# Graph convolution layers on 206250 edges, with gathers, softmax and scatter-add

A Trainium2 kernel in raw Bass, and a series of changes to it. Each change is traced through the code, then its result is given.

`scatter_messages` runs 101 turns of 16 slots of 128 edges, handled as four groups of four slots. The sync engine loads `keys`, `win` and `feat`. The tensor engine spreads the keys over the partitions (`bcast`, PSUM banks 0 to 3), picks window rows with one-hot matrices (`pick_rows`, banks 4 and 5) and adds messages of one node (`join`, banks 6 and 7). The vector engine builds the one-hots and adds the features, the scalar engine applies Relu and empties `join`'s banks, and the GPSIMD engine scatters with an adding DMA into four partial tables. Counting semaphores order all of this, and several of them (`broadcast`, `message`, `spread`, `joined`, `copied`) start with a credit that stands for buffers free at the outset.

## The inputs

The reference program's inputs, by name, type and shape:

~~~text
x: float32 [6250, 64]
src: int32 [206250]
dst: int32 [206250]
edge_attr_16: float32 [206250, 16]
edge_attr_32: float32 [206250, 32]
edge_attr_64: float32 [206250, 64]
edge_type_8: int32 [206250]
L0_gnn_q1_w: float32 [64, 64]
L0_gnn_q1_b: float32 [64]
L0_gnn_k1_w: float32 [64, 64]
L0_gnn_k1_b: float32 [64]
L0_gnn_v1_w: float32 [64, 64]
L0_gnn_v1_b: float32 [64]
L0_gnn_e1_w: float32 [32, 64]
L0_gnn_s1_w: float32 [64, 64]
L0_gnn_s1_b: float32 [64]
L0_gnn_q2_w: float32 [64, 64]
L0_gnn_q2_b: float32 [64]
L0_gnn_k2_w: float32 [64, 64]
L0_gnn_k2_b: float32 [64]
L0_gnn_v2_w: float32 [64, 64]
L0_gnn_v2_b: float32 [64]
L0_gnn_e2_w: float32 [32, 64]
L0_gnn_s2_w: float32 [64, 64]
L0_gnn_s2_b: float32 [64]
L0_gnn_skip_w: float32 [128, 64]
L0_gnn_skip_b: float32 [64]
L1_gnn_basis: float32 [3, 4, 64, 64]
L1_gnn_comp: float32 [3, 8, 4]
L1_gnn_root: float32 [3, 64, 64]
L1_gnn_bias: float32 [3, 64]
L2_gnn_W1: float32 [64, 128]
L2_gnn_b1: float32 [128]
L2_gnn_ln_g: float32 [128]
L2_gnn_ln_b: float32 [128]
L2_gnn_W2: float32 [128, 64]
L2_gnn_b2: float32 [64]
L2_gnn_eps: float32 [1]
L3_gnn_W_l: float32 [64, 64]
L3_gnn_b_l: float32 [64]
L3_gnn_W_r: float32 [64, 64]
L3_gnn_W_e: float32 [16, 64]
L3_gnn_b_e: float32 [64]
~~~

## The kernel

This version passes the check below. Parts that the changes do not touch are left out, as marked.

~~~python
from contextlib import ExitStack, contextmanager
import concourse.bass as bass
from concourse import mybir
F32 = mybir.dt.float32
BF16 = mybir.dt.bfloat16
I32 = mybir.dt.int32
ALU = mybir.AluOpType
ACT = mybir.ActivationFunctionType
AX = mybir.AxisListType
P = 128
D = 64
N = 6250
E = 206250
SLOTS = 16
HALF = SLOTS // 2
GROUP = 4
GROUPS = SLOTS // GROUP
TURNS = -(-E // (P * SLOTS))
T = TURNS * SLOTS
ROW = SLOTS * P
NT = 50
NROWS = NT * P
CHUNKS = 16
CW = 404
NCOLS = CHUNKS * CW
RELS = 8
BASES = 4
LAYERS = 3
COPIES = 4
BIG = 3.0e38
EPS = 1e-5
NODE_SLOTS = 5
assert NROWS >= N + 1 + P and NCOLS >= N + P
WIDTHS = [
# ... lines 35 to 44 left out
WCOL = {}
# ... lines 46 to 49 left out
WTOTAL = _at
class Buffers:
    def __init__(self, nc, ctx):
        def sb(name, shape, dt):
            return ctx.enter_context(nc.sbuf_tensor(name, shape, dt))
# ... lines 55 to 75 left out
        self.psum = ctx.enter_context(nc.psum_tensor("psum", [P, 8, 512], F32))
    def w(self, name, rows=P):
        a, n = WCOL[name]
        return self.weights[0:rows, a:a + n]
# ... lines 80 to 83 left out
def stage(nc):
# ... lines 85 to 88 left out
    nc.all_engine_barrier()
def tiles_of(g):
    return range(g * GROUP, (g + 1) * GROUP)
def sems(nc, ctx, *names):
    return [nc.alloc_semaphore(name=f"{n}_{nc.next_id()}") for n in names]
def by_slot(columns):
    return columns[:, 0:T].rearrange("p (i u) -> p u i", u=SLOTS)
def load_inputs(nc, b, io):
    with stage(nc) as ctx:
# ... lines 98 to 102 left out
        def _(sp):
            sp.dma_start(b.weights[:, :], io["weights"]).then_inc(loaded, 16)
            sp.dma_start(b.acc[0:D, 0:LAYERS * BASES * D], io["basis"]).then_inc(loaded, 16)
            sp.dma_start(comp, io["comp"]).then_inc(loaded, 16)
            sp.dma_start(b.node_a[0:D + 1, :], io["x_t"]).then_inc(loaded, 16)
            sp.dma_start(b.x[:, :], io["x_rows"]).then_inc(loaded, 16)
            sp.dma_start(b.src_ids[:, :], io["src_lane"]).then_inc(loaded, 16)
            sp.dma_start(b.rel_ids[:, :], io["type_lane"]).then_inc(loaded, 16)
            sp.dma_start(b.window[:, :], io["window"]).then_inc(loaded, 16)
            sp.wait_ge(loaded, 128)
        @block.tensor
        def _(pe):
            pe.wait_ge(loaded, 128)
            for n in (1, 2):
                pe.matmul(b.psum[0:65, n, 0:32], lhsT=b.w(f"q{n}_t", D), rhs=b.w(f"e{n}_t", D),
                          start=True, stop=True).then_inc(folded, 1)
# ... lines 119 to 183 left out
def copy_lanes(dve, link, b, columns):
    for q in range(4):
        link(dve.tensor_copy(by_slot(columns)[:, 4 * q:4 * q + 4, :],
                             b.psum[:, q, :].rearrange("p (u e) -> p u e", e=P)[:, :, 0:TURNS]))
def edge_tables(nc, b, io, rows_dram):
    with stage(nc) as ctx:
        loaded, chain, ready, turned, carry_ready, carry_turned, stored = sems(
# ... lines 191 to 211 left out
        def _(sp):
            sp.dma_start(dst_i, io["dst_turn"]).then_inc(loaded, 16)
            sp.dma_start(kind_i, io["type_turn"]).then_inc(loaded, 16)
            sp.wait_ge(ready, 1)
            sp.dma_start(src_i, io["src_turn"]).then_inc(loaded, 16)
            sp.wait_ge(ready, 5)
            sp.dma_start(rows_dram[0].rearrange("(i e) -> i e", i=TURNS), rows_hi).then_inc(stored, 16)
            sp.dma_start(rows_dram[1].rearrange("(i e) -> i e", i=TURNS), rows_lo).then_inc(stored, 16)
            sp.wait_ge(stored, 32)
        @block.tensor
        def _(pe):
            lanes_from_turns(pe, b, this, ready, 1, turned)
            lanes_from_turns(pe, b, ahead, ready, 2, turned)
            carry_rows(pe, b, cols[:, 0], RELS, carry_ready, carry_turned, 0)
            carry_rows(pe, b, cols[:, 1], RELS, carry_ready, carry_turned, 1)
            lanes_from_turns(pe, b, total, ready, 4, turned)
        @block.vector
        def _(dve):
# ... lines 230 to 290 left out
            link(dve.memset(b.node_b[64:65, :], 1.0))
def node_rows(nc, b, source, weights, ncols, rows, table):
    with stage(nc) as ctx:
        staged, made, copied, gate = sems(nc, ctx, "nr_staged", "nr_made", "nr_copied", "nr_gate")
# ... lines 295 to 300 left out
        def _(act):
            with act.Fori(0, turns) as i:
                for u in range(NODE_SLOTS):
                    n = i * NODE_SLOTS + u
                    act.wait_ge(made, n + 1)
                    act.sem_inc(gate, 1)
                    act.copy(b.edge_t[0:rows, u * P:(u + 1) * P],
                             source[0:rows, bass.ds(n * P, P)]).then_inc(staged, 1)
        @block.tensor
        def _(pe):
            pe.sem_inc(made, NODE_SLOTS)
            with pe.Fori(0, turns) as i:
                for u in range(NODE_SLOTS):
                    n = i * NODE_SLOTS + u
                    pe.wait_ge(staged, n + 1)
                    pe.wait_ge(copied, n + 1)
                    pe.matmul(b.psum[:, u, 0:ncols], lhsT=b.edge_t[0:rows, u * P:(u + 1) * P],
                              rhs=weights, start=True, stop=True).then_inc(made, 1)
        @block.vector
        def _(dve):
            dve.sem_inc(copied, NODE_SLOTS)
            with dve.Fori(0, turns) as i:
                for u in range(NODE_SLOTS):
                    n = i * NODE_SLOTS + u
                    dve.wait_ge(made, NODE_SLOTS + n + 1)
                    dve.wait_ge(stored[u], 16 * i + 16)
                    dve.tensor_copy(out[:, u, :], b.psum[:, u, 0:ncols]).then_inc(copied, 1)
# ... lines 328 to 344 left out
        def _(pe):
            with pe.Fori(0, CHUNKS // 2) as i:
                for u in range(2):
                    pe.wait_ge(copied, 2 * i + u + 1)
                    pe.sem_inc(gate, 1)
                    pe.matmul(b.psum[0:96, u, 0:CW], lhsT=weights,
                              rhs=source[0:D + 1, bass.ds((2 * i + u) * CW, CW)],
                              start=True, stop=True).then_inc(made, 1)
        @block.scalar
        def _(act):
            act.sem_inc(copied, 2)
            with act.Fori(0, CHUNKS // 2) as i:
                for u in range(2):
                    act.wait_ge(made, 2 * i + u + 1)
                    act.sem_inc(gate, 1)
                    act.copy(b.query[0:96, bass.ds((2 * i + u) * CW, CW)],
                             b.psum[0:96, u, 0:CW]).then_inc(copied, 1)
def first_ids(act, b, index, ids):
    for g in range(GROUPS):
        mine = slice(g * GROUP, (g + 1) * GROUP)
        act.copy(b.ids[:, mine], index[:, mine]).then_inc(ids, 1)
def next_ids(act, b, index, ids, i, g):
    act.copy(b.ids[:, g * GROUP:(g + 1) * GROUP],
             index[:, bass.ds((i + 1) * SLOTS + g * GROUP, GROUP)]).then_inc(ids, 1)
def edge_scores(nc, b, io, table, values):
    with stage(nc) as ctx:
        ids, turned, keyed, scored, picked, gate, offs, kept = sems(
            nc, ctx, "sc_ids", "sc_turned", "sc_keyed", "sc_scored", "sc_picked", "sc_gate", "sc_offs", "sc_kept")
        got = sems(nc, ctx, *[f"sc_got{g}" for g in range(GROUPS)])
        spilled = sems(nc, ctx, "sc_spilled0", "sc_spilled1")
        feats = sems(nc, ctx, "sc_feats0", "sc_feats1")
        off16 = b.hot[:, 0, 0:SLOTS]
        score16 = b.hot[:, 0, SLOTS:2 * SLOTS]
        block = ctx.enter_context(nc.Block())
        @block.gpsimd
        def _(pool):
            with pool.Fori(0, TURNS) as i:
                for g in range(GROUPS):
# ... lines 383 to 387 left out
                    pool.sem_inc(gate, 1)
                    for u in tiles_of(g):
                        pool.indirect_dma_start(
                            out=b.ring[:, u, :], out_offset=None, in_=table,
                            in_offset=bass.IndirectOffsetOnAxis(ap=b.ids[:, u:u + 1], axis=0)).then_inc(got[g], 16)
        @block.sync
        def _(sp):
            for h in range(2):
                sp.sem_inc(spilled[h], 16)
            with sp.Fori(0, TURNS) as i:
                for h in range(2):
                    sp.wait_ge(scored, i * GROUPS + 2 * h + 2)
                    sp.dma_start(b.edge_t[D:D + 32, h * HALF * P:(h + 1) * HALF * P],
                                 io["ea32_t"][:, bass.ds(i * ROW + h * HALF * P, HALF * P)]).then_inc(feats[h], 16)
                    for g in (2 * h, 2 * h + 1):
                        sp.wait_ge(got[g], 16 * GROUP * (i + 1))
                    sp.dma_start(values[:, bass.ds(i * SLOTS + h * HALF, HALF), :],
                                 b.ring[:, h * HALF:(h + 1) * HALF, D:2 * D]).then_inc(spilled[h], 16)
            for h in range(2):
                sp.wait_ge(spilled[h], 16 * TURNS + 16)
        def turn_keys(pe, i, g):
            pe.wait_ge(got[g], 16 * GROUP * (i + 1))
            pe.wait_ge(keyed, i * GROUPS + g + 1)
            pe.sem_inc(gate, 1)
            for u in tiles_of(g):
                ins = pe.transpose(b.psum[0:D, g % 2, (u % GROUP) * P:(u % GROUP + 1) * P], b.ring[:, u, 0:D],
                                   b.ident())
            ins.then_inc(turned, 1)
        def score(pe, i, g, starts):
            pe.wait_ge(keyed, 2 + i * GROUPS + g + 1)
            if g % 2 == 0:
                pe.wait_ge(feats[g // 2], 16 * i + 16)
            pe.wait_ge(picked, i * GROUPS + g + 1)
            pe.sem_inc(gate, 1)
            for u in tiles_of(g):
                ins = pe.matmul(b.psum[:, 2 + g % 2, (u % GROUP) * P:(u % GROUP + 1) * P],
                                lhsT=b.edge_t[0:96, u * P:(u + 1) * P],
                                rhs=b.query[0:96, bass.ds(starts[u % GROUP], P)], start=True, stop=True)
            ins.then_inc(scored, 1)
        def pe_turn(pe, i, last):
            for g in range(GROUPS):
                starts = [pe.value_load(b.window[0:1, bass.ds(i * SLOTS + u, 1)], min_val=0, max_val=N)
                          for u in tiles_of(g)]
                if g + 1 < GROUPS:
                    turn_keys(pe, i, g + 1)
# ... lines 433 to 436 left out
        def _(pe):
            pe.sem_inc(turned, GROUPS)
            pe.sem_inc(scored, GROUPS)
            turn_keys(pe, 0, 0)
            with pe.Fori(0, TURNS - 1) as i:
                pe_turn(pe, i, False)
            pe_turn(pe, TURNS - 1, True)
# ... lines 444 to 455 left out
        def _(dve):
            dve.sem_inc(picked, 2)
            with dve.Fori(0, TURNS) as i:
                dve.tensor_copy(off16, b.dst_off[:, bass.ds(i * SLOTS, SLOTS)]).then_inc(offs, 1)
                dve.wait_ge(offs, i + 1)
                for g in range(GROUPS):
                    dve.wait_ge(scored, GROUPS + i * GROUPS + g + 1)
                    for u in tiles_of(g):
                        found = b.psum[:, 2 + g % 2, (u % GROUP) * P:(u % GROUP + 1) * P]
                        ins = dve.scalar_tensor_tensor(
# ... lines 466 to 471 left out
def softmax_parts(nc, b, io):
    with stage(nc) as ctx:
        loaded, chain, turned, ready, carry_ready, carry_turned, shifted, raised = sems(
            nc, ctx, "sm_loaded", "sm_chain", "sm_turned", "sm_ready", "sm_carry_ready", "sm_carry_turned",
            "sm_shifted", "sm_raised")
# ... lines 477 to 484 left out
        def _(sp):
            sp.dma_start(dst, io["dst_turn"]).then_inc(loaded, 16)
        @block.tensor
        def _(pe):
            for u in range(SLOTS):
                ins = pe.transpose(b.psum[0:TURNS, u // 4, (u % 4) * P:(u % 4 + 1) * P],
                                   by_slot(b.score)[:, u, :], b.ident())
            ins.then_inc(turned, 1)
            carry_rows(pe, b, cols[:, 0], 1, carry_ready, carry_turned, 0)
            carry_rows(pe, b, cols[:, 1], 1, carry_ready, carry_turned, 1)
            lanes_from_turns(pe, b, by_turn, raised, 1, turned)
        @block.scalar
        def _(act):
            act.wait_ge(shifted, 1)
            act.activation(by_turn, by_turn, ACT.Exp, scale=float(D) ** -0.5).then_inc(raised, 1)
# ... lines 500 to 531 left out
ATTEND, RELATE, AVERAGE = range(3)
SUM_ROWS = {ATTEND: 97, RELATE: 64, AVERAGE: 82}
def sum_edges(nc, b, io, what, source):
# ... lines 535 to 537 left out
    with stage(nc) as ctx:
        ids, hot, summed, added, gate, offs, cleared, extra, zeroed = sems(
            nc, ctx, "su_ids", "su_hot", "su_summed", "su_added", "su_gate", "su_offs", "su_cleared", "su_extra",
            "su_zeroed")
        got = sems(nc, ctx, *[f"su_got{g}" for g in range(GROUPS)]) if index is not None else None
        rows_in = sems(nc, ctx, "su_rows0", "su_rows1")
        off16, wt16 = b.ring_hot[:, 0:SLOTS], b.ring_hot[:, SLOTS:2 * SLOTS]
        feats16 = b.ring_hot[:, 2 * SLOTS:18 * SLOTS].rearrange("p (u f) -> p u f", u=SLOTS)
# ... lines 546 to 548 left out
        if index is not None:
            @block.gpsimd
            def _(pool):
                with pool.Fori(0, TURNS) as i:
                    for g in range(GROUPS):
                        pool.wait_ge(ids, i * GROUPS + g + 1)
                        pool.wait_ge(summed, i * GROUPS + g + 1)
                        pool.sem_inc(gate, 1)
                        for u in tiles_of(g):
                            pool.indirect_dma_start(
                                out=b.ring[:, u, 0:D], out_offset=None, in_=source,
                                in_offset=bass.IndirectOffsetOnAxis(ap=b.ids[:, u:u + 1], axis=0)
                            ).then_inc(got[g], 16)
            @block.scalar
            def _(act):
                first_ids(act, b, index, ids)
                with act.Fori(0, TURNS) as i:
                    for g in range(GROUPS):
                        act.wait_ge(summed, GROUPS + i * GROUPS + g + 1)
                        act.sem_inc(gate, 1)
                        next_ids(act, b, index, ids, i, g)
        if what != RELATE:
            @block.sync
            def _(sp):
                with sp.Fori(0, TURNS) as i:
                    for h in range(2):
                        half = slice(h * HALF, (h + 1) * HALF)
                        if what == ATTEND:
                            sp.wait_ge(summed, i * GROUPS + 2 * h + 2)
                            sp.dma_start(b.ring[:, half, 0:D],
                                         source[:, bass.ds(i * SLOTS + h * HALF, HALF), :]).then_inc(rows_in[h], 16)
                            sp.dma_start(b.ring[:, half, D:D + 32],
                                         io["ea32"][:, bass.ds(i * SLOTS + h * HALF, HALF), :]).then_inc(
                                             rows_in[h], 16)
                        else:
                            sp.wait_ge(extra, 2 * (2 * i + h) + 2)
                            sp.dma_start(feats16[:, half, :],
                                         io["ea16"][:, bass.ds(i * SLOTS + h * HALF, HALF), :]).then_inc(
                                             rows_in[h], 16)
        @block.tensor
        def _(pe):
            pe.sem_inc(summed, GROUPS)
            pe.wait_ge(zeroed, 1)
            with pe.Fori(0, TURNS) as i:
                for g in range(GROUPS):
                    away = [None] + [pe.value_load(b.window_gap[0:1, bass.ds(i * SLOTS + u, 1)],
                                                   min_val=0, max_val=(GROUP - 1) * P)
                                     for u in tiles_of(g)[1:]]
                    pe.wait_ge(added, i * GROUPS + g + 1)
                    bank = b.psum[0:rows, g % 2, :]
# ... lines 599 to 607 left out
                    pe.sem_inc(gate, 1)
                    for v, u in enumerate(tiles_of(g)):
                        place = bank[:, 0:P] if v == 0 else b.psum[0:rows, g % 2, bass.ds(away[v], P)]
                        ins = pe.matmul(place, lhsT=b.ring[:, u, 0:rows], rhs=hots[:, g % 2, v, :],
                                        start=False, stop=(v == GROUP - 1), skip_group_check=True)
                    ins.then_inc(summed, 1)
        def make_hots(dve, i, g):
            dve.wait_ge(summed, GROUPS - 2 + i * GROUPS + g + 1)
            for v, u in enumerate(tiles_of(g)):
                if weight is None:
                    ins = dve.tensor_scalar(hots[:, g % 2, v, :], b.w("iota"), off16[:, u:u + 1], None, ALU.is_equal)
# ... lines 619 to 629 left out
        def mark_last(dve, i, h):
            half = slice(h * HALF, (h + 1) * HALF)
            dve.wait_ge(rows_in[h], 16 * i + 16)
            dve.wait_ge(summed, i * GROUPS + 2 * h + 2)
            flag = b.is_last[:, bass.ds(i * SLOTS + h * HALF, HALF)].rearrange("p (u o) -> p u o", o=1)
            dve.tensor_tensor(b.ring[:, half, 65:81], feats16[:, half, :],
                              flag.broadcast_to([P, HALF, 16]), ALU.mult).then_inc(extra, 1)
            dve.tensor_copy(b.ring[:, half, 81:82], flag).then_inc(extra, 1)
        @block.vector
        def _(dve):
# ... lines 640 to 652 left out
            with dve.Fori(0, TURNS) as i:
                for g in range(GROUPS):
                    if what == AVERAGE and g % 2 == 0:
                        mark_last(dve, i, g // 2)
                    start = dve.value_load(b.window[0:1, bass.ds(i * SLOTS + g * GROUP, 1)], min_val=0, max_val=N)
                    if g + 1 < GROUPS:
                        make_hots(dve, i, g + 1)
# ... lines 660 to 667 left out
def divide_sums(nc, b, top, under, least, beside, relu, source, target):
    rows = top.shape[0]
    with stage(nc) as ctx:
        made, read, gate, step = sems(nc, ctx, "ds_made", "ds_read", "ds_gate", "ds_step")
        t = b.edge_t[0:D, 0:2 * CW].rearrange("p (u n) -> p u n", u=2)
        block = ctx.enter_context(nc.Block())
        @block.tensor
        def _(pe):
            with pe.Fori(0, CHUNKS // 2) as i:
                for u in range(2):
# ... lines 678 to 681 left out
                    pe.matmul(b.psum[0:D, 4 * u + 1, 0:CW], lhsT=under, rhs=b.acc[0:rows, at],
                              start=True, stop=True)
                    for k, (w, array, r) in enumerate(beside):
                        ins = pe.matmul(b.psum[0:D, 4 * u + 2, 0:CW], lhsT=w, rhs=array[0:r, at],
                                        start=(k == 0), stop=(k == len(beside) - 1))
# ... lines 687 to 706 left out
def add_root(nc, b, root, features):
    with stage(nc) as ctx:
        made, read, gate, step = sems(nc, ctx, "ar_made", "ar_read", "ar_gate", "ar_step")
        t = b.edge_t[0:D, 0:2 * CW].rearrange("p (u n) -> p u n", u=2)
        block = ctx.enter_context(nc.Block())
        @block.tensor
        def _(pe):
            with pe.Fori(0, CHUNKS // 2) as i:
                for u in range(2):
                    pe.wait_ge(read, 2 * i + u + 1)
                    pe.sem_inc(gate, 1)
                    pe.matmul(b.psum[0:D, u, 0:CW], lhsT=root, rhs=features[0:D + 1, bass.ds((2 * i + u) * CW, CW)],
                              start=True, stop=True).then_inc(made, 1)
# ... lines 720 to 731 left out
def add_rows(nc, b, parts, relu):
    with stage(nc) as ctx:
        staged, made, added, gate = sems(nc, ctx, "ad_staged", "ad_made", "ad_added", "ad_gate")
        held = b.edge_t[:, 0:2 * NODE_SLOTS * P].rearrange("p (k u n) -> p k u n", k=2, u=NODE_SLOTS)
        turns = NT // NODE_SLOTS
# ... lines 737 to 739 left out
        def _(act):
            with act.Fori(0, turns) as i:
                for u in range(NODE_SLOTS):
                    n = i * NODE_SLOTS + u
                    act.wait_ge(made, n + 1)
                    act.sem_inc(gate, 1)
                    for k, (array, rows, _) in enumerate(parts):
                        act.copy(held[0:rows, k, u, :], array[0:rows, bass.ds(n * P, P)]).then_inc(staged, 1)
        @block.tensor
        def _(pe):
            pe.sem_inc(made, NODE_SLOTS)
            with pe.Fori(0, turns) as i:
                for u in range(NODE_SLOTS):
                    n = i * NODE_SLOTS + u
                    pe.wait_ge(staged, m * n + m)
                    pe.wait_ge(added, n + 1)
                    for k, (_, rows, w) in enumerate(parts):
                        ins = pe.matmul(b.psum[:, u, 0:D], lhsT=held[0:rows, k, u, :], rhs=w,
                                        start=(k == 0), stop=(k == m - 1))
                    ins.then_inc(made, 1)
        @block.vector
        def _(dve):
            dve.sem_inc(added, NODE_SLOTS)
            with dve.Fori(0, turns) as i:
                for u in range(NODE_SLOTS):
                    n = i * NODE_SLOTS + u
                    dve.wait_ge(made, NODE_SLOTS + n + 1)
                    xt = b.x[:, bass.ds(n * D, D)]
                    dve.scalar_tensor_tensor(out=xt, in0=b.psum[:, u, 0:D], scalar=0.0 if relu else -BIG,
                                             in1=xt, op0=ALU.max, op1=ALU.add).then_inc(added, 1)
# ... lines 770 to 782 left out
def turn_nodes(nc, b, rows, width, turned_to, ones):
    with stage(nc) as ctx:
        staged, made, copied, gate = sems(nc, ctx, "tn_staged", "tn_made", "tn_copied", "tn_gate")
        held = b.edge_t[:, 0:NODE_SLOTS * P].rearrange("p (u n) -> p u n", u=NODE_SLOTS)
        turns = NT // NODE_SLOTS
        block = ctx.enter_context(nc.Block())
        @block.scalar
        def _(act):
            with act.Fori(0, turns) as i:
                for u in range(NODE_SLOTS):
                    n = i * NODE_SLOTS + u
                    act.wait_ge(made, n + 1)
                    act.sem_inc(gate, 1)
                    act.copy(held[:, u, 0:width], rows[:, bass.ds(n * width, width)]).then_inc(staged, 1)
        @block.tensor
        def _(pe):
            pe.sem_inc(made, NODE_SLOTS)
            with pe.Fori(0, turns) as i:
                for u in range(NODE_SLOTS):
                    n = i * NODE_SLOTS + u
                    pe.wait_ge(staged, n + 1)
                    pe.wait_ge(copied, n + 1)
                    pe.sem_inc(gate, 1)
                    pe.transpose(b.psum[0:width, u, 0:P], held[:, u, 0:width], b.ident()).then_inc(made, 1)
        @block.vector
        def _(dve):
            dve.sem_inc(copied, NODE_SLOTS)
            with dve.Fori(0, turns) as i:
                for u in range(NODE_SLOTS):
                    n = i * NODE_SLOTS + u
                    dve.wait_ge(made, NODE_SLOTS + n + 1)
                    dve.sem_inc(gate, 1)
                    dve.tensor_copy(turned_to[0:width, bass.ds(n * P, P)],
                                    b.psum[0:width, u, 0:P]).then_inc(copied, 1)
def norm_x(nc, b, out):
    with stage(nc) as ctx:
        chain, asked, rooted, stored = sems(nc, ctx, "nx_chain", "nx_asked", "nx_rooted", "nx_stored")
        x = b.x[:, :].rearrange("p (t d) -> p t d", d=D)
        spare = b.acc[:, 0:NT * D].rearrange("p (t d) -> p t d", d=D)
        stats = b.hot[:, 0, :]
        var = stats[:, NT:2 * NT]
        full = out.shape[0] // P
        block = ctx.enter_context(nc.Block())
        @block.vector
        def _(dve):
            done = [0]
            def link(ins):
                done[0] += 1
                ins.then_inc(chain, 1)
                dve.wait_ge(chain, done[0])
            def act_wait(_):
                dve.sem_inc(asked, 1)
                dve.wait_ge(rooted, 1)
            normalize(dve, link, b, x, D, spare, stats, act_wait)
            dve.sem_inc(asked, 1)
        @block.scalar
        def _(act):
            act.wait_ge(asked, 1)
            act.sqrt(var, var).then_inc(rooted, 1)
        @block.sync
        def _(sp):
            sp.wait_ge(asked, 2)
            sp.dma_start(out[0:full * P, :].rearrange("(t p) d -> p t d", p=P), x[:, 0:full, :]).then_inc(stored, 16)
            rest = out.shape[0] - full * P
            if rest:
                sp.dma_start(out[full * P:, :], x[0:rest, full, :]).then_inc(stored, 16)
            sp.wait_ge(stored, 32 if rest else 16)
def scatter_messages(nc, b, io, table, rows_dram, partial):
    with stage(nc) as ctx:
        broadcast, spread, hot, moved, joined, ordered, offs = sems(
            nc, ctx, "me_broadcast", "me_spread", "me_hot", "me_moved", "me_joined", "me_ordered", "me_offs")
        message, relued, copied, zeroed, cleared, freed = sems(
            nc, ctx, "me_message", "me_relued", "me_copied", "me_zeroed", "me_cleared", "me_freed")
        key_rows = sems(nc, ctx, "me_key_rows0", "me_key_rows1")
        feats = sems(nc, ctx, "me_feats0", "me_feats1")
        windows = sems(nc, ctx, *[f"me_windows{g}" for g in range(GROUPS)])
        sent = sems(nc, ctx, *[f"me_sent{k}" for k in range(COPIES)])
        big = b.query
        o = [0]
        def take(n):
            o[0] += n
            return big[:, o[0] - n:o[0]]
        win = take(SLOTS * D).rearrange("p (u d) -> p u d", u=SLOTS)
        feat = take(SLOTS * D).rearrange("p (u d) -> p u d", u=SLOTS)
        keys = take(ROW)[0:2, :].bitcast(BF16).rearrange("p (u w) -> p u w", u=SLOTS)
        out_hot = b.hot
        same, before = (b.edge_t[:, k * 2 * GROUP * P:(k + 1) * 2 * GROUP * P].rearrange(
            "p (g u n) -> p g u n", g=2, u=GROUP) for k in range(2))
        msg = take(2 * GROUP * D).rearrange("p (g u d) -> p g u d", g=2, u=GROUP)
        total = take(2 * GROUP * D).rearrange("p (g u d) -> p g u d", g=2, u=GROUP)
        src_all, spare_all = b.rel_wt, b.score
        src_f = take(SLOTS)
        spare = take(SLOTS)
        earlier = take(SLOTS)
        moves = take(SLOTS)
        ids = b.ids
        bc = b.psum[:, 0:4, :].rearrange("p (g q) (v w e) -> p g q v w e", g=2, v=2, w=2)
        block = ctx.enter_context(nc.Block())
        @block.sync
        def _(sp):
            with sp.Fori(0, TURNS) as i:
                for g in range(GROUPS):
                    starts = [sp.value_load(b.window[0:1, bass.ds(i * SLOTS + u, 1)], min_val=0, max_val=N)
                              for u in tiles_of(g)]
                    h = g // 2
                    half = slice(h * HALF, (h + 1) * HALF)
                    if g % 2 == 0:
                        sp.wait_ge(broadcast, i * GROUPS + g + 2)
                        sp.dma_start(keys[:, half, :].rearrange("o u w -> o (u w)"),
                                     rows_dram[:, bass.ds((i * SLOTS + h * HALF) * 2 * P, HALF * 2 * P)]
                                     ).then_inc(key_rows[h], 16)
                    sp.wait_ge(message, i * GROUPS + g + 1)
                    for v, u in enumerate(tiles_of(g)):
                        sp.dma_start(win[:, u, :], table[bass.ds(starts[v], P), :]).then_inc(windows[g], 16)
                    if g % 2 == 1:
                        sp.dma_start(feat[:, half, :],
                                     io["ea64"][:, bass.ds(i * SLOTS + h * HALF, HALF), :]).then_inc(feats[h], 16)
        def bcast(pe, i, g):
            if g % 2 == 0:
                pe.wait_ge(key_rows[g // 2], 16 * i + 16)
            pe.wait_ge(spread, i * GROUPS + g + 1)
            for q in range(2):
                u = g * GROUP + 2 * q
                ins = pe.matmul(b.psum[:, 2 * (g % 2) + q, :], lhsT=b.bcast_w[0:2, :],
                                rhs=keys[0:2, u:u + 2, :].rearrange("p u w -> p (u w)"), start=True, stop=True)
            ins.then_inc(broadcast, 1)
        def pick_rows(pe, i, g):
            pe.wait_ge(windows[g], 16 * GROUP * (i + 1))
            pe.wait_ge(hot, i * GROUPS + g + 1)
            pe.wait_ge(message, GROUPS - 2 + i * GROUPS + g + 1)
            for v, u in enumerate(tiles_of(g)):
                ins = pe.matmul(b.psum[:, 4 + g % 2, v * D:(v + 1) * D], lhsT=out_hot[:, v, :], rhs=win[:, u, :],
                                start=True, stop=True)
            ins.then_inc(moved, 1)
        def join(pe, i, g):
            pe.wait_ge(relued, i * GROUPS + g + 1)
            pe.wait_ge(copied, i * GROUPS + g + 1)
            for v in range(GROUP):
                ins = pe.matmul(b.psum[:, 6 + g % 2, v * D:(v + 1) * D], lhsT=same[:, g % 2, v, :],
                                rhs=msg[:, g % 2, v, :], start=True, stop=True)
            ins.then_inc(joined, 1)
        def pe_turn(pe, i, last, first=False):
            for g in range(GROUPS):
                if g + 1 < GROUPS:
                    bcast(pe, i, g + 1)
                elif not last:
                    bcast(pe, i + 1, 0)
                pick_rows(pe, i, g)
                if g >= 1:
                    join(pe, i, g - 1)
                elif not first:
                    join(pe, i - 1, GROUPS - 1)
        @block.tensor
        def _(pe):
            pe.sem_inc(broadcast, GROUPS)
            pe.sem_inc(joined, 2)
            bcast(pe, 0, 0)
            pe_turn(pe, 0, False, True)
            with pe.Fori(1, TURNS - 1) as i:
                pe_turn(pe, i, False)
            pe_turn(pe, TURNS - 1, True)
            join(pe, TURNS - 1, GROUPS - 1)
        @block.scalar
        def _(act):
            act.sem_inc(copied, 2)
            def relu(i, g):
                act.wait_ge(message, GROUPS + i * GROUPS + g + 1)
                act.activation(msg[:, g % 2, :, :], msg[:, g % 2, :, :], ACT.Relu).then_inc(relued, 1)
            def copy(i, g):
                act.wait_ge(joined, 2 + i * GROUPS + g + 1)
                act.wait_ge(freed, HALF + i * SLOTS + g * GROUP + GROUP)
                act.copy(total[:, g % 2, :, :], b.psum[:, 6 + g % 2, 0:GROUP * D].rearrange(
                    "p (u d) -> p u d", u=GROUP)).then_inc(copied, 1)
            def act_turn(i, first):
                for g in range(GROUPS):
                    relu(i, g)
                    if g >= 1:
                        copy(i, g - 1)
                    elif not first:
                        copy(i - 1, GROUPS - 1)
            act_turn(0, True)
            with act.Fori(1, TURNS) as i:
                act_turn(i, False)
            copy(TURNS - 1, GROUPS - 1)
        @block.vector
        def _(dve):
            dve.memset(b.acc[:, 0:NT * D], 0.0).then_inc(zeroed, 1)
            dve.sem_inc(spread, 2)
            dve.sem_inc(message, GROUPS)
            def add_feats(i, g):
                dve.wait_ge(moved, i * GROUPS + g + 1)
                if g % 2 == 0:
                    dve.wait_ge(feats[g // 2], 16 * i + 16)
                dve.tensor_tensor(msg[:, g % 2, :, :].rearrange("p u d -> p (u d)"),
                                  b.psum[:, 4 + g % 2, 0:GROUP * D],
                                  feat[:, g * GROUP:(g + 1) * GROUP, :].rearrange("p u d -> p (u d)"),
                                  ALU.add).then_inc(message, 1)
            def fetch(i):
                dve.tensor_copy(src_f, src_all[:, bass.ds(i * SLOTS, SLOTS)]).then_inc(offs, 1)
                dve.tensor_copy(spare, spare_all[:, bass.ds(i * SLOTS, SLOTS)]).then_inc(offs, 1)
            dve.tensor_copy(src_all[:, :], b.src_ids[:, :]).then_inc(offs, 1)
            dve.wait_ge(offs, 1)
            dve.tensor_scalar(spare_all[:, :], src_all[:, :], -1.0, b.w("trash"), ALU.mult, ALU.add).then_inc(offs, 1)
            dve.wait_ge(offs, 2)
            with dve.Fori(0, TURNS) as i:
                fetch(i)
                dve.wait_ge(offs, 2 + 2 * i + 2)
                for g in range(GROUPS):
                    n = i * GROUPS + g
                    dve.wait_ge(broadcast, GROUPS + n + 1)
                    for q in range(2):
                        ins = dve.tensor_scalar(out_hot[:, 2 * q:2 * q + 2, :], bc[:, g % 2, q, :, 1, :],
                                                b.w("lane"), None, ALU.is_equal)
                    ins.then_inc(hot, 1)
                    dve.wait_ge(joined, n + 1)
                    for v, u in enumerate(tiles_of(g)):
                        dve.tensor_scalar(same[:, g % 2, v, :], bc[:, g % 2, v // 2, v % 2, 0, :],
                                          src_f[:, u:u + 1], None, ALU.is_equal)
                    for v, u in enumerate(tiles_of(g)):
                        ins = dve.scalar_tensor_tensor(
                            out=before[:, g % 2, v, :], in0=bc[:, g % 2, v // 2, v % 2, 0, :], scalar=src_f[:, u:u + 1],
                            in1=b.w("below"), op0=ALU.is_equal, op1=ALU.mult, accum_out=earlier[:, u:u + 1])
                    ins.then_inc(spread, 1)
                    add_feats(i, g)
                    mine = slice(g * GROUP, (g + 1) * GROUP)
                    dve.wait_ge(spread, 2 + n + 1)
                    dve.scalar_tensor_tensor(out=moves[:, mine], in0=earlier[:, mine], scalar=0.0, in1=spare[:, mine],
                                             op0=ALU.is_gt, op1=ALU.mult).then_inc(ordered, 1)
                    dve.wait_ge(ordered, 2 * n + 1)
                    dve.wait_ge(freed, HALF + i * SLOTS + g * GROUP)
                    dve.tensor_tensor(ids[:, mine], moves[:, mine], src_f[:, mine], ALU.add).then_inc(ordered, 1)
                dve.wait_ge(ordered, 2 * GROUPS * (i + 1))
        @block.gpsimd
        def _(pool):
            pool.wait_ge(zeroed, 1)
            for c in range(COPIES):
                pool.dma_start(partial[c].rearrange("(p t) d -> p (t d)", p=P),
                               b.acc[:, 0:NT * D]).then_inc(cleared, 16)
            pool.wait_ge(cleared, 16 * COPIES)
            pool.sem_inc(freed, COPIES + HALF)
            def pool_turn(i, first):
                for g in range(GROUPS):
                    pool.wait_ge(copied, 2 + i * GROUPS + g + 1)
                    pool.wait_ge(ordered, 2 * (i * GROUPS + g) + 2)
                    for v, u in enumerate(tiles_of(g)):
                        if not first or u >= COPIES:
                            pool.wait_ge(sent[u % COPIES], 16 * (i * (SLOTS // COPIES) + u // COPIES))
                        pool.sem_inc(freed, 1)
                        pool.indirect_dma_start(
                            out=partial[u % COPIES],
                            out_offset=bass.IndirectOffsetOnAxis(ap=ids[:, u:u + 1], axis=0),
                            in_=total[:, g % 2, v, :], in_offset=None,
                            compute_op=ALU.add).then_inc(sent[u % COPIES], 16)
            pool_turn(0, True)
            with pool.Fori(1, TURNS) as i:
# ... lines 1038 to 1040 left out
def gather_partials(nc, b, partial):
    with stage(nc) as ctx:
        loaded, chain = sems(nc, ctx, "gp_loaded", "gp_chain")
        total = b.acc[:, 0:NT * D]
        parts = [b.query[:, 0:NT * D], b.query[:, NT * D:2 * NT * D],
# ... lines 1046 to 1048 left out
        def _(sp):
            with sp.Fori(0, NT) as t:
                for k in range(COPIES):
                    sp.dma_start(parts[k][:, bass.ds(t * D, D)],
                                 partial[k][bass.ds(t * P, P), :]).then_inc(loaded, 16)
            sp.wait_ge(loaded, 16 * COPIES * NT)
# ... lines 1055 to 1068 left out
def widen(nc, b):
    with stage(nc) as ctx:
        staged, made, copied, gate = sems(nc, ctx, "wi_staged", "wi_made", "wi_copied", "wi_gate")
        held = b.edge_t[:, 0:NODE_SLOTS * P].rearrange("p (u n) -> p u n", u=NODE_SLOTS)
        turns = NT // NODE_SLOTS
        block = ctx.enter_context(nc.Block())
        @block.scalar
        def _(act):
            with act.Fori(0, turns) as i:
                for u in range(NODE_SLOTS):
                    n = i * NODE_SLOTS + u
                    act.wait_ge(made, n + 1)
                    act.sem_inc(gate, 1)
                    act.copy(held[0:D + 1, u, :], b.node_b[0:D + 1, bass.ds(n * P, P)]).then_inc(staged, 1)
        @block.tensor
        def _(pe):
            pe.sem_inc(made, NODE_SLOTS)
            with pe.Fori(0, turns) as i:
                for u in range(NODE_SLOTS):
                    n = i * NODE_SLOTS + u
                    pe.wait_ge(staged, n + 1)
                    pe.wait_ge(copied, n + 1)
                    pe.matmul(b.psum[:, u, 0:P], lhsT=held[0:D + 1, u, :], rhs=b.w("w1", D + 1),
                              start=True, stop=True).then_inc(made, 1)
        @block.vector
        def _(dve):
            dve.sem_inc(copied, NODE_SLOTS)
            with dve.Fori(0, turns) as i:
                for u in range(NODE_SLOTS):
                    n = i * NODE_SLOTS + u
                    dve.wait_ge(made, NODE_SLOTS + n + 1)
                    dve.sem_inc(gate, 1)
                    dve.tensor_copy(b.query[:, bass.ds(n * P, P)], b.psum[:, u, 0:P]).then_inc(copied, 1)
def norm_wide(nc, b):
    with stage(nc) as ctx:
        chain, asked, rooted = sems(nc, ctx, "nw_chain", "nw_asked", "nw_rooted")
        z = b.query[:, 0:NT * P].rearrange("p (t d) -> p t d", d=P)
        spare = b.acc[:, 0:NT * P].rearrange("p (t d) -> p t d", d=P)
# ... lines 1107 to 1126 left out
        def _(act):
            act.wait_ge(asked, 1)
            act.sqrt(var, var).then_inc(rooted, 1)
def program(nc, io, out):
    def dram(name, shape, dt=F32):
        return nc.dram_tensor(name, shape, dt, kind="Internal").ap()
# ... lines 1133 to 1135 left out
    x_table = dram("x_table", (NROWS, D))
    rows_dram = dram("rows_dram", (2, T * 2 * P), BF16)
    partial = [dram(f"partial{k}", (NROWS, D)) for k in range(COPIES)]
    with ExitStack() as ctx:
        b = Buffers(nc, ctx)
        load_inputs(nc, b, io)
        edge_tables(nc, b, io, rows_dram)
        for n, source, target in ((1, b.node_a, b.node_b), (2, b.node_b, b.node_a)):
            node_rows(nc, b, source, b.w(f"kv{n}", 65), 2 * D, 65, kv_table)
# ... lines 1145 to 1159 left out
        norm_x(nc, b, x_table)
        scatter_messages(nc, b, io, x_table, rows_dram, partial)
        gather_partials(nc, b, partial)
        restore_one(nc, b)
# ... lines 1164 to 1175 left out
def restore_one(nc, b):
    with stage(nc) as ctx:
        (set_,) = sems(nc, ctx, "ro_set")
        block = ctx.enter_context(nc.Block())
        @block.vector
        def _(dve):
            dve.memset(b.node_b[64:65, :], 1.0).then_inc(set_, 1)
def kernel(**inputs):
# ... lines 1184 to 1255 left out
    arrays = {
# ... lines 1257 to 1262 left out
        "type_lane": lane(a["edge_type_8"], 0, SLOTS),
        "window": np.ascontiguousarray(dst.reshape(T, P)[:, 0].reshape(1, T)),
        "dst_turn": dst_turn,
        "type_turn": turn(a["edge_type_8"], 0).reshape(TURNS, ROW),
# ... lines 1267 to 1269 left out
        "ea16": lane(a["edge_attr_16"], 0),
        "ea64": lane(a["edge_attr_64"], 0),
    }
    nc = _bacc.Bacc("TRN2", target_bir_lowering=False, num_devices=1)
    io = {k: nc.dram_tensor(f"in_{k}", v.shape, _mybir.dt.from_np(v.dtype), kind="ExternalInput").ap()
          for k, v in arrays.items()}
    out = nc.dram_tensor("out", (N, D), _mybir.dt.float32, kind="ExternalOutput").ap()
# ... lines 1277 to 1280 left out
~~~

## The check

Each version is built for the chip and then run in the instruction-level simulator with its race detector on. The run must end, and the outputs must be finite and agree with the reference within bounds. A version can fail by a data race (a PSUM bank conflict among them), a semaphore race, a deadlock, NaN or inf, wrong values, a read of memory that it has not written, or a refusal by the build. The simulator fills memory that was never written with NaN and refuses most reads of bytes that still belong to an earlier tile.

## Change 1, to the kernel above

This one passes the check and is taken as given; a later change starts from it.

~~~diff
--- before.py
+++ after.py
@@ -881,25 +881,22 @@
         @block.sync
         def _(sp):
             with sp.Fori(0, TURNS) as i:
-                for g in range(GROUPS):
-                    starts = [sp.value_load(b.window[0:1, bass.ds(i * SLOTS + u, 1)], min_val=0, max_val=N)
-                              for u in tiles_of(g)]
-                    h = g // 2
+                for h in range(2):
                     half = slice(h * HALF, (h + 1) * HALF)
-                    if g % 2 == 0:
-                        sp.wait_ge(broadcast, i * GROUPS + g + 2)
-                        sp.dma_start(keys[:, half, :].rearrange("o u w -> o (u w)"),
-                                     rows_dram[:, bass.ds((i * SLOTS + h * HALF) * 2 * P, HALF * 2 * P)]
+                    sp.wait_ge(message, i * GROUPS + 2 * h + 2)
+                    for r in range(2):
+                        sp.dma_start(keys[r:r + 1, half, :].rearrange("o u w -> o (u w)"),
+                                     rows_dram[r:r + 1, bass.ds((i * SLOTS + h * HALF) * 2 * P, HALF * 2 * P)]
                                      ).then_inc(key_rows[h], 16)
-                    sp.wait_ge(message, i * GROUPS + g + 1)
-                    for v, u in enumerate(tiles_of(g)):
-                        sp.dma_start(win[:, u, :], table[bass.ds(starts[v], P), :]).then_inc(windows[g], 16)
-                    if g % 2 == 1:
-                        sp.dma_start(feat[:, half, :],
-                                     io["ea64"][:, bass.ds(i * SLOTS + h * HALF, HALF), :]).then_inc(feats[h], 16)
+                    sp.dma_start(feat[:, half, :],
+                                 io["ea64"][:, bass.ds(i * SLOTS + h * HALF, HALF), :]).then_inc(feats[h], 16)
+                    starts = [sp.value_load(b.window[0:1, bass.ds(i * SLOTS + h * HALF + v, 1)],
+                                            min_val=0, max_val=N) for v in range(HALF)]
+                    for v in range(HALF):
+                        sp.dma_start(win[:, h * HALF + v, :], table[bass.ds(starts[v], P), :]).then_inc(windows[h], 16)
         def bcast(pe, i, g):
             if g % 2 == 0:
-                pe.wait_ge(key_rows[g // 2], 16 * i + 16)
+                pe.wait_ge(key_rows[g // 2], 32 * i + 32)
             pe.wait_ge(spread, i * GROUPS + g + 1)
             for q in range(2):
                 u = g * GROUP + 2 * q
@@ -907,7 +904,8 @@
                                 rhs=keys[0:2, u:u + 2, :].rearrange("p u w -> p (u w)"), start=True, stop=True)
             ins.then_inc(broadcast, 1)
         def pick_rows(pe, i, g):
-            pe.wait_ge(windows[g], 16 * GROUP * (i + 1))
+            if g % 2 == 0:
+                pe.wait_ge(windows[g // 2], (16 * HALF) * (i + 1))
             pe.wait_ge(hot, i * GROUPS + g + 1)
             pe.wait_ge(message, GROUPS - 2 + i * GROUPS + g + 1)
             for v, u in enumerate(tiles_of(g)):
@@ -934,7 +932,6 @@
                     join(pe, i - 1, GROUPS - 1)
         @block.tensor
         def _(pe):
-            pe.sem_inc(broadcast, GROUPS)
             pe.sem_inc(joined, 2)
             bcast(pe, 0, 0)
             pe_turn(pe, 0, False, True)
@@ -989,7 +986,7 @@
                 dve.wait_ge(offs, 2 + 2 * i + 2)
                 for g in range(GROUPS):
                     n = i * GROUPS + g
-                    dve.wait_ge(broadcast, GROUPS + n + 1)
+                    dve.wait_ge(broadcast, n + 1)
                     for q in range(2):
                         ins = dve.tensor_scalar(out_hot[:, 2 * q:2 * q + 2, :], bc[:, g % 2, q, :, 1, :],
                                                 b.w("lane"), None, ALU.is_equal)
~~~

## Change 2, to the kernel above

~~~diff
--- before.py
+++ after.py
@@ -884,19 +884,18 @@
                 for g in range(GROUPS):
                     starts = [sp.value_load(b.window[0:1, bass.ds(i * SLOTS + u, 1)], min_val=0, max_val=N)
                               for u in tiles_of(g)]
-                    h = g // 2
-                    half = slice(h * HALF, (h + 1) * HALF)
-                    if g % 2 == 0:
-                        sp.wait_ge(broadcast, i * GROUPS + g + 2)
-                        sp.dma_start(keys[:, half, :].rearrange("o u w -> o (u w)"),
-                                     rows_dram[:, bass.ds((i * SLOTS + h * HALF) * 2 * P, HALF * 2 * P)]
-                                     ).then_inc(key_rows[h], 16)
                     sp.wait_ge(message, i * GROUPS + g + 1)
                     for v, u in enumerate(tiles_of(g)):
                         sp.dma_start(win[:, u, :], table[bass.ds(starts[v], P), :]).then_inc(windows[g], 16)
-                    if g % 2 == 1:
-                        sp.dma_start(feat[:, half, :],
-                                     io["ea64"][:, bass.ds(i * SLOTS + h * HALF, HALF), :]).then_inc(feats[h], 16)
+                    if g % 2 == 0:
+                        continue
+                    h = g // 2
+                    half = slice(h * HALF, (h + 1) * HALF)
+                    sp.dma_start(keys[:, half, :].rearrange("o u w -> o (u w)"),
+                                 rows_dram[:, bass.ds((i * SLOTS + h * HALF) * 2 * P, HALF * 2 * P)]
+                                 ).then_inc(key_rows[h], 16)
+                    sp.dma_start(feat[:, half, :],
+                                 io["ea64"][:, bass.ds(i * SLOTS + h * HALF, HALF), :]).then_inc(feats[h], 16)
         def bcast(pe, i, g):
             if g % 2 == 0:
                 pe.wait_ge(key_rows[g // 2], 16 * i + 16)
~~~

The change moves the load of `keys` after the window loads of each odd group and orders it by the wait on `message`, with the sync engine's wait on `broadcast` removed. Two things are to be checked: whether that `message` count implies that both groups' `bcast` matmuls have read the old half of `keys`, and whether the later load still lets `bcast` pass `key_rows` without a circular wait.

At odd `g` = 2h + 1 the sync engine has passed `sp.wait_ge(message, i * GROUPS + g + 1)`, a count of 4i + 2h + 2. Less the credit of 4, that is `add_feats` through group 2h + 1 of turn i - 1. Before that instruction the vector engine passed `dve.wait_ge(broadcast, GROUPS + n + 1)`, and with `pe.sem_inc(broadcast, GROUPS)` this count is reached only when `bcast` of group `n` has completed. Groups 2h and 2h + 1 have both read the old half of `keys` before the load is issued.

In turn 0 the four `message` counts are 1 to 4, all within the credit, so both halves are loaded at once and `bcast(pe, 0, 0)` gets its 16 on `key_rows[0]`. Later, `bcast(pe, i + 1, 0)` needs the load behind `add_feats` of group 1 in turn i; its `pick_rows` stands two groups earlier on the tensor engine. `bcast` of group 2 in turn i + 1 needs `add_feats` of group 3 in turn i, whose `pick_rows` belongs to the preceding `pe_turn`. Neither wait depends on itself.

Verdict: it passes the check.

Result: the version passed the check.

## Change 3, on top of change 1

This one passes the check and is taken as given; some later changes start from it.

~~~diff
--- before.py
+++ after.py
@@ -855,7 +855,7 @@
             nc, ctx, "me_message", "me_relued", "me_copied", "me_zeroed", "me_cleared", "me_freed")
         key_rows = sems(nc, ctx, "me_key_rows0", "me_key_rows1")
         feats = sems(nc, ctx, "me_feats0", "me_feats1")
-        windows = sems(nc, ctx, *[f"me_windows{g}" for g in range(GROUPS)])
+        windows = sems(nc, ctx, "me_windows0", "me_windows1")
         sent = sems(nc, ctx, *[f"me_sent{k}" for k in range(COPIES)])
         big = b.query
         o = [0]
~~~

## Change 4, on top of change 3

~~~diff
--- before.py
+++ after.py
@@ -932,6 +932,7 @@
                     join(pe, i - 1, GROUPS - 1)
         @block.tensor
         def _(pe):
+            pe.sem_inc(broadcast, GROUPS)
             pe.sem_inc(joined, 2)
             bcast(pe, 0, 0)
             pe_turn(pe, 0, False, True)
~~~

The change adds an increment of `broadcast` by `GROUPS` at the start of the tensor engine's program in `scatter_messages`. Two things are to be checked: whether the sync engine's reload of `keys`, ordered by `message`, still follows the `bcast` that reads the old half, and whether the vector engine's wait for `broadcast` at `n + 1` implies that group `n` is in `bc`.

The sync engine reloads half `h` of `keys` in turn i after `message` shows `add_feats` of group 2h + 1 in turn i - 1. That instruction waited on `moved`, which `pick_rows` raises after `bcast` of the same group on the tensor engine, where matmuls complete in program order. The reload stays behind the read, whatever `broadcast` starts at.

In the version it starts from, `broadcast` begins at 0 and the vector engine waits for `n + 1`. Now `pe.sem_inc(broadcast, GROUPS)` makes it 4 before any matmul, so for `n` = 0 the wait for 1 can pass with nothing written. `bcast(pe, 0, 0)` writes banks 0 and 1 through `b.psum[:, 2 * (g % 2) + q, :]`. The vector engine's first `tensor_scalar` into `out_hot` reads bank 0 through `bc[:, g % 2, q, :, 1, :]`, and no other wait before it concerns that matmul.

Read and write of bank 0 are unordered. By the Trainium skill (PSUM — Partial Sum Buffer) two engines on one bank and quadrant at once raise a collision error and the read can return wrong data.

Verdict: it fails with a data race.

Result: the version failed with a data race.

~~~text
PsumBankConflict: PSUM bank conflict (core 0): DVE READ(psum) and the earlier PE WRITE(psum) both use PSUM bank 0, partitions 0-31, and nothing orders them: the earlier instruction is PE instruction #17357 and engine DVE is only synchronized with PE instructions through #17356. Two engines may not access one 2048-byte PSUM bank within the same 32-partition quadrant at the same time, reads included and whether or not their bytes overlap (here partitions 0-127 on PE and 0-127 on DVE): the bank is one single-ported RAM per partition and the hardware does not arbitrate. On trn2 the NEFF runs to completion and NRT reports TRAINIUM_NC_ERROR_TYPE_PSUM_COLLISION (NRT_EXEC_COMPLETED_WITH_ERR, code 1004), a colliding read can return corrupted data and a colliding Activation or DVE write is mostly dropped; measured for every pairing of a PE write, an Activation read or write and a DVE read or write in one block, clean across quadrants and across banks. Order the two with a semaphore wait, or put them on different banks. (neuron-cc's scheduler fences such pairs, in a pass concourse does not run; Tile serializes the accesses to each PSUM bank.)
[cut]
~~~

## Change 5, on top of change 3

~~~diff
--- before.py
+++ after.py
@@ -986,7 +986,7 @@
                 dve.wait_ge(offs, 2 + 2 * i + 2)
                 for g in range(GROUPS):
                     n = i * GROUPS + g
-                    dve.wait_ge(broadcast, n + 1)
+                    dve.wait_ge(broadcast, GROUPS + n + 1)
                     for q in range(2):
                         ins = dve.tensor_scalar(out_hot[:, 2 * q:2 * q + 2, :], bc[:, g % 2, q, :, 1, :],
                                                 b.w("lane"), None, ALU.is_equal)
~~~

The change raises the count of `broadcast` for which the vector engine waits in `scatter_messages` from `n + 1` to `GROUPS + n + 1`. Two things are to be checked: whether `broadcast` can reach that count while `bcast` itself waits on `spread`, and whether the increments of `broadcast` over all turns suffice for the waits of the last turn.

In the version it starts from, `broadcast` starts at 0 and gains 1 per `bcast`. `bcast` waits for `spread` at `i * GROUPS + g + 1`, and `dve.sem_inc(spread, 2)` lets groups 0 and 1 of turn 0 through, so `broadcast` becomes 2. Next on the tensor engine is `pick_rows` for group 0. `windows[0]` reaches its 128 under the `message` credit, and then `pe.wait_ge(hot, i * GROUPS + g + 1)` asks for 1.

For `n` = 0 the vector engine now asks `broadcast` for 4 + 0 + 1 = 5, ahead of the `tensor_scalar` that carries `ins.then_inc(hot, 1)`. It holds 2 of 5 and waits for more `bcast`; the tensor engine holds 0 of 1 on `hot` and waits for the vector engine. Group 2's `bcast` would also ask `spread` for 3, and the increment past its credit of 2 comes later in that same vector group.

Over 101 turns there are 404 increments, while the last wait, `n` = 403, asks for 408. That second shortfall is never reached, because the circle closes at `n` = 0.

Verdict: it deadlocks.

Result: the version deadlocked.

~~~text
DeadlockException: Deadlock detected!
simulate(): machine quiescent with 9 timeline(s) still parked — deadlock:
  Core 0: DVE waits for PE, PE waits for DVE.
  The program has branches, so an instruction said to be still to come may never run.
  Core 0: DVE is stuck at I-9597 (TensorScalarPtr, kernel.py:991): me_broadcast_8848 (Sem100) is 2 and must be >= 5. PE I-9263 (Matmult, kernel.py:903) would add 1, but comes 7 instructions after I-9255, where PE is stuck; 9 more instructions would add to it.
  Core 0: PE is stuck at I-9255 (EventSemaphore, just before kernel.py:912): me_hot_8850 (Sem102) is 0 and must be >= 1. DVE I-9598 (TensorScalarPtr, kernel.py:991) would add 1, but comes 1 instruction after I-9597, where DVE is stuck; 3 more instructions would add to it.
[cut]
~~~

## Change 6, on top of change 2

~~~diff
--- before.py
+++ after.py
@@ -988,7 +988,7 @@
                 dve.wait_ge(offs, 2 + 2 * i + 2)
                 for g in range(GROUPS):
                     n = i * GROUPS + g
-                    dve.wait_ge(broadcast, GROUPS + n + 1)
+                    dve.wait_ge(broadcast, n + 1)
                     for q in range(2):
                         ins = dve.tensor_scalar(out_hot[:, 2 * q:2 * q + 2, :], bc[:, g % 2, q, :, 1, :],
                                                 b.w("lane"), None, ALU.is_equal)
~~~

The change lowers the count of `broadcast` for which the vector engine waits in `scatter_messages` from `GROUPS + n + 1` to `n + 1`. Two things are to be checked: whether that count, with the tensor engine's initial increment of `broadcast`, implies that `bcast` has written group `n` before `bc` is read, and whether `message` still keeps the reload of `keys` behind `bcast`.

In the version it starts from, `pe.sem_inc(broadcast, GROUPS)` puts `broadcast` at 4 before the first matmul, and the old count of 5 for `n` = 0 required one real increment. The new count is 1, so the vector engine enters group 0 at once. Its `tensor_scalar` and `scalar_tensor_tensor` read `bc` in banks 0 and 1 while `bcast(pe, 0, 0)` may still be waiting for `key_rows[0]`.

That `bcast` is not held behind these reads either: it asks `spread` for 1 and the credit is 2. Its first matmul into `b.psum[:, 2 * (g % 2) + q, :]` writes bank 0, which `in0=bc[:, g % 2, v // 2, v % 2, 0, :]` reads for `v` = 0 and 1, with no semaphore between them. The vector engine can read before the keys exist, or the two engines can meet in bank 0.

The reload of `keys` is unaffected: `message` counts `add_feats`, which waits on `moved`, and `pick_rows` raises that after `bcast` of its group. The fault is the unordered use of banks 0 and 1 in group 0 of turn 0.

Verdict: it fails with a data race.

Result: the version failed with a data race.

~~~text
PsumBankConflict: PSUM bank conflict (core 0): PE WRITE(psum) and the earlier DVE READ(psum) both use PSUM bank 0, partitions 0-31, and nothing orders them: the earlier instruction is DVE instruction #15750 and engine PE is only synchronized with DVE instructions through #15737. Two engines may not access one 2048-byte PSUM bank within the same 32-partition quadrant at the same time, reads included and whether or not their bytes overlap (here partitions 0-127 on DVE and 0-127 on PE): the bank is one single-ported RAM per partition and the hardware does not arbitrate. On trn2 the NEFF runs to completion and NRT reports TRAINIUM_NC_ERROR_TYPE_PSUM_COLLISION (NRT_EXEC_COMPLETED_WITH_ERR, code 1004), a colliding read can return corrupted data and a colliding Activation or DVE write is mostly dropped; measured for every pairing of a PE write, an Activation read or write and a DVE read or write in one block, clean across quadrants and across banks. Order the two with a semaphore wait, or put them on different banks. (neuron-cc's scheduler fences such pairs, in a pass concourse does not run; Tile serializes the accesses to each PSUM bank.)
[cut]
~~~
